# A change to a kernel

A Trainium2 kernel in raw Bass. Each change is traced through the code before it is run; then its result is given, and at the end why.

## The inputs

From the reference program:

~~~python
kernel_name = 'mk_seq_postln_d1_jaxref_r4_1a4246'
~~~

The reference program's inputs, by name, type and shape:

~~~text
L0_attn_hidden_states: float32 [16, 512, 256]
L0_attn_Wq: float32 [256, 256]
L0_attn_Wk: float32 [256, 256]
L0_attn_Wv: float32 [256, 256]
L0_attn_Wb: float32 [4, 256]
L0_attn_qconv_w: float32 [256, 4]
L0_attn_kconv_w: float32 [256, 4]
L0_attn_vconv_w: float32 [256, 4]
L0_attn_fir_short_w: float32 [4, 64, 3]
L0_attn_fir_long_w: float32 [4, 64, 63]
L0_attn_gate_w1: float32 [512, 288]
L0_attn_gate_b1: float32 [512]
L0_attn_gate_w2: float32 [16, 512]
L0_attn_log_temp: float32 [4]
L0_attn_base_bias: float32 [4, 4]
L0_attn_floor_raw: float32 [4, 4]
L0_attn_onorm_w: float32 [64]
L0_attn_Wo: float32 [256, 256]
L0_ffn_router_w: float32 [256, 8]
L0_ffn_router_b: float32 [8]
L0_ffn_we_gate: float32 [8, 256, 256]
L0_ffn_we_up: float32 [8, 256, 256]
L0_ffn_we_down: float32 [8, 256, 256]
~~~

## The kernel

This version passes the check below. Parts that the changes do not touch are left out, as marked.

~~~python
from contextlib import ExitStack
import concourse.bass as bass
from concourse import mybir
F32 = mybir.dt.float32
F32R = mybir.dt.float32r
BF16 = mybir.dt.bfloat16
U32 = mybir.dt.uint32
I32 = mybir.dt.int32
ALU = mybir.AluOpType
ACT = mybir.ActivationFunctionType
AX = mybir.AxisListType
P = 128
BATCH, SEQ, D = 16, 512, 256
HEADS, DH = 4, 64
TOKENS = BATCH * SEQ
TILES = TOKENS // P
TPB = SEQ // P
CH = D // P
PAIRS = BATCH // 2
PT = 2 * TPB
# ... lines 21 to 26 left out
def need(eng, sem, value):
    if isinstance(value, int) and value <= 0:
        return
    eng.wait_ge(sem, value)
# ... lines 31 to 33 left out
        eng.nop(nofuse=True)
# ... lines 35 to 41 left out
def conv_and_fir(nc, t):
    G = BATCH * CH
    HALF = P // 2
    TB, RV, NF, XB, LAG = 8, 4, 3, 4, 4
# ... lines 46 to 53 left out
        def sem(name):
            sems.append(nc.alloc_semaphore(name="A_" + name))
            return sems[-1]
# ... lines 57 to 59 left out
        v_tok = sb("v_tok", [P, 2, TPB, D])
# ... lines 61 to 74 left out
        conv = part(2 * SEQ).rearrange("p (u n) -> p u n", u=2)
# ... lines 76 to 171 left out
                def project(n):
                    s, m = n // CH, n % CH
                    pe.wait_ge(x_in[s % XB], 16 * (s // XB + 1))
                    need(pe, taps, 3 * (n - 1))
                    for c in range(CH):
                        mm = nc.tensor.matmul(ps_x[n % 2][:], wv[:, c, m * P:(m + 1) * P],
                                              x_t[:, s % XB, c, :], start=c == 0, stop=c == CH - 1)
                    mm.then_inc(projected, 1)
# ... lines 180 to 324 left out
LANE = 32
PATHS = 4
HID_CH = GATE_HID // P
BLK = 32
# ... lines 329 to 339 left out
def delta_and_gate(nc, t, keep):
    with ExitStack() as ctx:
# ... lines 342 to 345 left out
        def sem(name):
            return ctx.enter_context(nc.semaphore("B_" + name))
# ... lines 348 to 355 left out
        before = sb("before", [P, P], BF16); ones = sb("ones", [P, P], BF16)
# ... lines 357 to 359 left out
        conv = sb("conv", [P, 2, SEQ]); sq = sb("sq", [P, 2, SEQ])
        kraw = sb("kraw", [P, CH, PTOK]); k_t = sb("k_t", [P, CH, PTOK]); q_t = sb("q_t", [P, CH, PTOK])
        k_tok = sb("k_tok", [P, PT, D])
# ... lines 363 to 365 left out
        a_sb, at_t = area[:, 0], area[:, 1]
        mt = area[:, 2].rearrange("p t h s -> p (t h) s")
        z = sb("z", [P, BLK, BLK]); zt = sb("zt", [P, BLK, BLK])
        xf = sb("xf", [P, UNITS, 2 * BLK])
        s_bd = sb("s_bd", [P, 4, P])
        r_sb = sb("r_sb", [P, 2, HEADS, DH]); u_sb = sb("u_sb", [P, 2, HEADS, DH])
        v_tok = sb("v_tok", [P, PT, D]); delta = sb("delta", [P, PT, D])
# ... lines 373 to 375 left out
        bnst = sb("bn", [P, PT, PATHS, HEADS, 6]); dm = sb("dm", [P, PT, STATS // 2]); gst = sb("gst", [P, PT, 3, STATS])
        st_t = sb("st_t", [3 * STATS, SEQ], F32R)
        lg = sb("lg", [P, UNITS, PATHS]); s32 = sb("s32", [P, UNITS]); r32 = sb("r32", [P, UNITS])
        o_t = sb("o_t", [P, 2, CH, SEQ])
        lbn = sb("lbn", [P, PT, 6]); mv = sb("mv", [P, PT, 2]); rstd = sb("rstd", [P, PT]); shift = sb("shift", [P, PT])
        rl = sb("rl", [P, PT, NEXP]); mx8 = sb("mx8", [P, PT, 8]); mi8 = sb("mi8", [P, PT, 8], U32)
        ef = sb("ef", [P, PT * TOPK]); oh = sb("oh", [P, PT * TOPK, NEXP])
# ... lines 383 to 389 stand in the diff
        squares = sq[:].rearrange("p c (a b) -> p (c a) b", b=D)
        z2 = hid[:].rearrange("p c (a b) -> p (c a) b", b=2 * BLK)
        X = [ps("x0"), ps("x1")]
        B2, B3, B4, B5, SM, TR = (ps(n) for n in ("b2", "b3", "b4", "b5", "small", "turn"))
        w_in = sem("weights_in"); pool_c = sem("pool_const"); dve_c = sem("dve_const"); act_c = sem("act_const")
        xa_in, xg_in = sem("xa_in"), sem("xg_in")
        v_in = sem("v_in")
        sl_in = [sem(f"short_long_in{i}") for i in range(2)]; x_in = [sem(f"x_in{i}") for i in range(2)]
# ... lines 398 to 400 left out
        rooted, rn_ok = sem("norm_rooted"), sem("norm_ok")
        k_turned, k_kept, k_back, kt_kept = sem("k_turned"), sem("k_kept"), sem("k_back"), sem("kt_kept")
        a_mm, a_kept, at_mm, at_kept = sem("a_mm"), sem("a_kept"), sem("at_mm"), sem("at_kept")
        at_masked = sem("at_masked")
# ... lines 405 to 412 stand in the diff
        raw_mm, raw_kept = sem("raw_logits"), sem("raw_logits_kept")
        sm_dve, sm_exp = sem("softmax_dve"), sem("softmax_exp")
        mixp, mix = sem("mix_pool"), [sem(f"mix_dve{i}") for i in range(2)]
        sq_ok, rms_rt = sem("rms_squared"), sem("rms_rooted")
        o_turned, o_kept, wo_mm = sem("o_turned"), sem("o_kept"), sem("wo_mm")
        ln, ln_rt, x1_ok = sem("ln_dve"), sem("ln_rooted"), sem("x1_normed")
        x1_turned, x1_kept, rt_mm = sem("x1_turned"), sem("x1_kept"), sem("router_mm")
        rt, ranked, carried = sem("route_dve"), sem("ranked"), sem("carried")
# ... lines 421 to 425 left out
        POOL_C = 14 + 4 + 6
        SOLVE = 2 * (BLK - 2)
        LN, RT, ST = 8, 13, 10
        tails = (TR, B3)
# ... lines 430 to 432 left out
        with nc.Block() as block:
            @block.sync
            def _(sp):
# ... lines 436 to 448 left out
                def load_xa(p):
                    hold(sp, beta_mm, p)
                    hold(sp, projected, 8 * p)
                    sp.dma_start(xa[:], xd[:, :, bass.ds(p * PTOK, PTOK)]).then_inc(xa_in, 16)
# ... lines 453 to 468 left out
                def load_xg(i, b):
                    hold(sp, gate_mm, 4 * (2 * i + b))
                    sp.dma_start(xg[:], xd[:, :, bass.ds(i * PTOK + b * SEQ, SEQ)]).then_inc(xg_in, 16)
# ... lines 472 to 501 left out
                load_xa(0)
# ... lines 503 to 521 stand in the diff
                    if has_next:
                        load_paths(i + 1)
                step(0, False, True, True)
                with sp.Fori(1, PAIRS - 2) as i:
# ... lines 526 to 535 left out
            def _(pool):
# ... lines 537 to 552 left out
                pool.affine_select(out=before[:], in_=before[:], compare_op=ALU.is_gt, fill=0.0, base=0,
                                   pattern=[[1, P]], channel_multiplier=-1).then_inc(pool_c, 1)
                for h, (op, base, mul) in enumerate(((ALU.is_gt, DH, -1), (ALU.is_ge, -DH, 1))):
                    for g in range(4):
                        one = headsel[:, g, 2 * g + h:2 * g + h + 1]
# ... lines 558 to 567 stand in the diff
                    pool.affine_select(out=z[:], in_=z[:], compare_op=ALU.is_gt, fill=0.0, base=0,
                                       pattern=[[1, BLK], [-1, BLK]], channel_multiplier=0).then_inc(masked, 1)
                    pool.wait_ge(masked, 2 * p + 1)
                    pool.nop(nofuse=True)
                    pool.affine_select(out=z[:], in_=z[:], compare_op=ALU.not_equal, fill=1.0, base=0,
# ... lines 573 to 578 stand in the diff
                                       pattern=[[0, UNITS], [1, P]], channel_multiplier=-1).then_inc(at_masked, 1)
                def mix_pool(i, b):
                    half = 2 * i + b
                    p3 = lambda k: lg[:, 16 * b:16 * b + 16, k:k + 1].to_broadcast([P, 16, DH])
# ... lines 583 to 588 left out
                    pool.wait_ge(mixp, 3 * half + 2)
                    pool.tensor_tensor(sh[:, b], sh[:, b], tmp[:], ALU.add).then_inc(mixp, 1)
                def scatter(i):
                    pool.wait_ge(rt, RT * (i + 1))
                    pool.nop(nofuse=True)
# ... lines 594 to 612 stand in the diff
                step(PAIRS - 1, True, False)
                pool.wait_ge(scattered, 16 * PT * TOPK * (PAIRS - 1))
            @block.tensor
# ... lines 616 to 622 stand in the diff
# ... lines 623 to 634 left out
                def select(p, g):
                    pe.wait_ge(squared, 8 * p + g + 1)
                    for j in range(TPB):
                        i = mm(SM[j * LANE:(j + 1) * LANE, 0:P], headsel[:, g % 4, :], sq[:, g % 2, j * P:(j + 1) * P],
                               start=g % 4 == 0, stop=g % 4 == 3, skip_group_check=True)
                    i.then_inc(selected, 1)
                def turn_norms(p, kq):
                    hold(pe, rooted, 2 * p + kq + 1)
# ... lines 643 to 648 stand in the diff
                                i = mm(SM[j * LANE:(j + 1) * LANE, (2 + b) * P:(3 + b) * P], wb[:, c, :],
                                       xa[:, c, b * SEQ + j * P:b * SEQ + (j + 1) * P], start=c == 0, stop=c == CH - 1,
                                       skip_group_check=True)
                    i.then_inc(beta_mm, 1)
                def turn_betas(p):
                    pe.wait_ge(beta_th, p + 1)
                    for b in range(2):
                        i = nc.tensor.transpose(SM[:, (2 + b) * P:(3 + b) * P], th[:, b * P:(b + 1) * P], ident[:])
                    i.then_inc(beta_turned, 1)
# ... lines 658 to 672 left out
                def at_products(p, jj):
                    for c in range(4):
                        s = slice((2 * jj + c // 2) * P, (2 * jj + c // 2 + 1) * P)
                        for par in range(2):
                            i = mm(quad[2 * (jj % 2) + par][:, c * P:(c + 1) * P], k_t[hp(par), c % 2, s],
                                   q_t[hp(par), c % 2, s], start=True, stop=True)
# ... lines 679 to 685 stand in the diff
                    turn_k(p, 1)
                    turn_norms(p, 0)
                    project(p, 5)
# ... lines 689 to 716 left out
                    for jj in range(4):
                        if jj < 2:
                            pe.wait_ge(a_kept, 8 * p + 6 + 2 * jj)
# ... lines 720 to 726 stand in the diff
                    pe.wait_ge(x_back, 128 * (i + 1))
# ... lines 728 to 764 left out
                    for n_, bank in enumerate((B4, B5, B2, B3)):
                        for u in range(8 * n_, 8 * n_ + 8):
                            w = mm(bank[0:64, (u % 8) * 64:(u % 8 + 1) * 64], xf[0:64, u, :], z2[0:64, u, :],
                                   start=True, stop=True)
# ... lines 769 to 830 stand in the diff
# ... lines 831 to 855 left out
                def turn_logits(i, b, has_prev, has_next):
# ... lines 857 to 859 left out
                    if has_prev and b == 0:
                        pe.wait_ge(rt, RT * (i - 1) + 8)
                    hold(pe, raw_kept, half + 1)
                    for j in range(TPB):
                        o = 128 + (b * TPB + j) * 16
# ... lines 865 to 871 stand in the diff
                            if b:
                                pe.wait_ge(o_kept, 4 * i + m + 1)
                            for j in range(TPB):
                                w = nc.tensor.transpose(tails[m][:, j * P:(j + 1) * P], lo[:, b, j, m * P:(m + 1) * P], ident[:])
                            w.then_inc(o_turned, 1)
                def project_out(i, b):
# ... lines 878 to 908 left out
                def rank(i):
# ... lines 910 to 912 left out
                    mm(SM[:, at:end], before[:], m_bf[:].rearrange("p t e -> p (t e)"), start=True, stop=False,
                       skip_group_check=True)
                    for j in range(PT - 1):
                        mm(SM[:, at + NEXP * (j + 1):end].rearrange("p (t e) -> p t e", e=NEXP), ones[:],
                           m_bf[:, j:j + 1, :].to_broadcast([P, PT - 1 - j, NEXP]), start=False, stop=False,
                           skip_group_check=True)
# ... lines 919 to 936 stand in the diff
# ... lines 937 to 940 left out
                    for b in range(2):
# ... lines 942 to 954 stand in the diff
# ... lines 955 to 960 left out
            def _(act):
# ... lines 962 to 969 left out
                def group_a(p, g):
                    gg = g % 4
# ... lines 972 to 977 stand in the diff
                    b, m = gg // CH, gg % CH
                    dst = (kraw if g < 4 else q_t)[:, m, b * SEQ:(b + 1) * SEQ]
# ... lines 980 to 987 stand in the diff
                    need(act, selected, 8 * p + g - 1)
                    A(sq[:, g % 2], dst, ACT.Square).then_inc(squared, 1)
                def root_squares(p, kq):
                    act.wait_ge(selected, 8 * p + 4 * kq + 4)
                    if kq:
                        act.wait_ge(norms_turned, 2 * p + 1)
                    else:
                        need(act, norms_turned, 2 * p)
                    A(nr[:], SM[:, 0:P], ACT.Sqrt, bias=eps6[:, 0:1]).then_inc(rooted, 1)
                def keep_routes(i):
# ... lines 998 to 1000 left out
                    A(route[:], TR[:, 0:2 * P], ACT.Copy).then_inc(rt_kept, 1)
                def tanh(p):
                    act.wait_ge(beta_mm, p + 1)
                    need(act, beta_turned, p)
# ... lines 1005 to 1012 stand in the diff
                        A(k_t[:, j % CH, (j // CH) * SEQ:(j // CH + 1) * SEQ], (B5, B4)[j % 2][:], ACT.Copy).then_inc(kt_kept, 1)
                    group_b(p, 4)
# ... lines 1015 to 1028 left out
                def merge(i, k):
# ... lines 1030 to 1048 left out
                    else:
# ... lines 1050 to 1071 stand in the diff
                    half = 2 * i + b
                    act.wait_ge(st_turned, half + 1)
                    need(act, gate_mm, 4 * half)
                    A(st_t[:], TR[0:3 * STATS, :], ACT.Copy).then_inc(st_kept, 1)
# ... lines 1076 to 1081 left out
                def rms(i, b):
# ... lines 1083 to 1086 left out
                    A(squares, lo[:, b], ACT.Square).then_inc(sq_ok, 1)
# ... lines 1088 to 1096 stand in the diff
                    rms(i, 0)
                    if has_next:
                        merge(i + 1, 3)
# ... lines 1100 to 1111 stand in the diff
                def apply_norm(i):
# ... lines 1113 to 1117 left out
                def keep_x1(i, b):
                    act.wait_ge(wo_mm, 4 * (i + 1))
# ... lines 1120 to 1134 stand in the diff
                    else:
# ... lines 1136 to 1146 stand in the diff
                    keep_x1(PAIRS - 1, b)
                keep_routes(PAIRS - 1)
            @block.vector
            def _(dve):
# ... lines 1151 to 1161 left out
                V.tensor_scalar(floor16[:], floor16[:], 0.05, None, ALU.mult).then_inc(dve_c, 1)
                V.tensor_scalar(itemp[:], itemp[:], 1e-4, None, ALU.add).then_inc(dve_c, 1)
                dve.wait_ge(dve_c, 7)
                V.reciprocal(itemp[:], itemp[:]).then_inc(dve_c, 1)
# ... lines 1166 to 1172 stand in the diff
                    gg = g % 4
                    dve.wait_ge(tap3, 8 * p + g + 1)
                    for k in range(1, TAPS):
                        need(dve, taps, 24 * p + 3 * g + k - 1)
                        V.scalar_tensor_tensor(conv[:, g % 2, k:], X[g % 2][:, :SEQ - k],
                                               cw[:, g // 4, gg % CH, 3 - k:4 - k], conv[:, g % 2, k:],
                                               ALU.mult, ALU.add).then_inc(taps, 1)
# ... lines 1180 to 1192 left out
                def stage1b(p, last=None, first=False):
# ... lines 1194 to 1198 left out
                    tanh = SM[:, 2 * P:4 * P].rearrange("p (t r) -> p t r", r=LANE)[:, :, 0:HEADS]
                    V.tensor_scalar(beta[:], tanh, 0.5, 0.5, ALU.mult, ALU.add).then_inc(beta_ok, 1)
# ... lines 1201 to 1207 stand in the diff
                        jj, par = n_ // 2, n_ % 2
                        ts = slice(2 * jj, 2 * jj + 2)
# ... lines 1210 to 1264 left out
                def bn(s, k):
                    for b in range(2):
                        n_ = b * TPB + s
                        src = (sh[:, b, s], lo[:, b, s], v_tok[:, n_], delta[:, n_])[k]
                        for h in range(HEADS):
                            w = V.bn_stats(bnst[:, n_, (0, 1, 3, 2)[k], h, :], src[:, h * DH:(h + 1) * DH])
                    return w
                def recur(i, has_prev, has_next):
                    vv = v_tok[:].rearrange("p (b t) c -> p b t c", t=TPB)
# ... lines 1274 to 1335 stand in the diff
                    c = ST * i
                    dve.wait_ge(st_dve, c + 1)
                    need(dve, st_turned, 2 * i)
                    V.tensor_tensor(g[:, :, :, 0], f[:, :, :, 1], f[:, :, :, 4], ALU.add).then_inc(st_dve, 1)
                    V.tensor_tensor(dm[:], f[:, :, :, 1], f[:, :, :, 4], ALU.subtract).then_inc(st_dve, 1)
# ... lines 1341 to 1400 left out
                def scale_mix(i, b):
                    r = r32[:, 16 * b:16 * b + 16]
                    dve.wait_ge(rms_rt, 2 * i + b + 1)
                    V.reciprocal(r, s32[:, 16 * b:16 * b + 16]).then_inc(mix[b], 1)
# ... lines 1405 to 1413 stand in the diff
                    weigh(i, 1)
# ... lines 1415 to 1422 left out
                    scale_mix(i, 0)
# ... lines 1424 to 1429 stand in the diff
                    dve.wait_ge(x_in[b], 16 * (i + 1))
                    for j in range(2):
                        dve.wait_ge(wo_mm, 4 * i + 2 * b + j + 1)
                        V.tensor_tensor(x1[:, b, 2 * j:2 * j + 2, 0:D], x1[:, b, 2 * j:2 * j + 2, 0:D],
                                        tails[j][:].rearrange("p (t c) -> p t c", c=D), ALU.add).then_inc(ln, 1)
                def row_stats(i, b):
# ... lines 1436 to 1444 left out
                def scale_norm(i):
                    dve.wait_ge(ln_rt, i + 1)
                    V.reciprocal(rstd[:], rstd[:]).then_inc(ln, 1)
                    dve.wait_ge(ln, LN * i + 7)
                    V.scalar_tensor_tensor(shift[:], mv[:, :, 0], -1.0, rstd[:], ALU.mult, ALU.mult).then_inc(ln, 1)
# ... lines 1450 to 1480 left out
                def place(i):
# ... lines 1482 to 1488 left out
                    dve.wait_ge(rt, c + 9)
                    V.tensor_reduce(slot_f[:], oh[:], AX.X, ALU.add).then_inc(rt, 1)
                    dve.wait_ge(rt, c + 10)
                    dve.nop(nofuse=True)
                    V.tensor_copy(slot_u[:], slot_f[:]).then_inc(rt, 1)
# ... lines 1494 to 1506 stand in the diff
                        solver(i + 1)
                    else:
# ... lines 1509 to 1519 stand in the diff
                    row_stats(end, b)
                scale_norm(end)
# ... lines 1522 to 1533 left out
        def sem(name):
            return ctx.enter_context(nc.semaphore("C_" + name))
# ... lines 1536 to 1565 left out
        w_in, pool_c, idx, counted = keep["experts_in"], sem("pool_const"), sem("tables"), sem("counted")
# ... lines 1567 to 1742 left out
                def step(j, u):
                    if not isinstance(j, int) or j + 1 < NMOE:
                        keep_x(j + 1, 1 - u)
                    if not isinstance(j, int) or j > 1:
                        keep_a(j - 2, u)
                    silu(j, u)
                    if not isinstance(j, int) or j > 1:
                        keep_y(j - 2, u)
# ... lines 1751 to 1870 left out
                def step(j, k):
                    if not isinstance(j, int) or j + 1 < NMOE:
                        low_x(j + 1, (k + 1) % 2)
                    if not isinstance(j, int) or j > 1:
                        low_a(j - 2, k % 2)
                    gated(j, k % 2)
                    place(j - 1, (k + 3) % 4)
# ... lines 1878 to 1921 left out
def post_norm_layer(nc, t):
# ... lines 1923 to 1930 left out
    with ExitStack() as ctx:
# ... lines 1932 to 1936 left out
        keep = {
            "area": area, "wgu": wgu, "wg": wgu[:, :, :, 0:D], "wu": wgu[:, :, :, D:GU], "wd": wd,
            "experts_in": ctx.enter_context(nc.semaphore("experts_in")),
# ... lines 1940 to 1979 left out
~~~

## The check

Each version is built for the chip and then run in the instruction-level simulator with its race detector on. The run must end, and the outputs must be finite and agree with the reference within bounds. A version can fail by a data race, a semaphore race, a deadlock, NaN or inf, wrong values, a read of memory that it has not written, or a refusal by the build. The simulator fills memory that was never written with NaN and refuses most reads of bytes that still belong to an earlier tile.

## Change 1, to the kernel above

~~~diff
--- before.py
+++ after.py
@@ -383,7 +383,7 @@
         m_bf = sb("m_bf", [P, PT, NEXP], BF16); m_sum = sb("m_sum", [P, NEXP])
         tok2 = sb("tok2", [P, PT]); slot_f = sb("slot_f", [P, PT * TOPK])
         rk = sb("rk", [P, PT, NEXP])
-        z1 = conv[:].rearrange("p c (a b) -> p (c a) b", b=BLK)
+        z1 = z
         tmp = kraw[:, 0, :].rearrange("p (t c) -> p t c", c=D)
         raw_logits = conv
         w1_in = hid[0:3 * STATS, 0, 0:GATE_HID]
@@ -405,8 +405,8 @@
         a_out, z_in, masked, solve, zt_ok = sem("a_out"), sem("z_in"), sem("z_masked"), sem("solve"), sem("zt_ok")
         x_out, xt_out, x_back = sem("x_out"), sem("xt_out"), sem("x_back")
         m_pe, m_dve, m_act = sem("merge_pe"), sem("merge_dve"), sem("merge_act")
-        s_zero, r_p, r_q, r_r1, r_r, r_u, r_ub = (sem(n) for n in (
-            "s_zero", "rec_p", "rec_q", "rec_r1", "rec_r", "rec_u", "rec_ub"))
+        r_p, r_q, r_r1, r_r, r_u, r_ub = (sem(n) for n in (
+            "rec_p", "rec_q", "rec_r1", "rec_r", "rec_u", "rec_ub"))
         r_sx, r_s, r_o, r_out = sem("rec_sx"), sem("rec_s"), sem("rec_o"), sem("rec_out")
         st_dve, st_turned, st_kept = sem("stats_dve"), sem("stats_turned"), sem("stats_kept")
         gate_mm, gelu_ok, logit_mm = sem("gate_mm"), sem("gelu_ok"), sem("logit_mm")
@@ -503,19 +503,19 @@
                 load_v(0)
                 load_paths(0)
                 solve_dmas(0)
+                load_xa(1)
                 solved_dmas(0)
-                load_xa(1)
                 def step(i, has_prev, has_next, has_after):
                     load_xg(i, 0)
                     if has_prev:
                         store_x1(i - 1)
                     if has_next:
                         solve_dmas(i + 1)
-                    load_xg(i, 1)
-                    if has_next:
-                        solved_dmas(i + 1)
                     if has_after:
                         load_xa(i + 2)
+                    load_xg(i, 1)
+                    if has_next:
+                        solved_dmas(i + 1)
                     if has_next:
                         load_v(i + 1)
                     load_x1(i)
@@ -558,10 +558,6 @@
                         pool.affine_select(out=one, in_=one, compare_op=op, fill=0.0, base=base, pattern=[[0, 1]],
                                            channel_multiplier=mul).then_inc(pool_c, 1)
                 pool.memset(m_acc[:], 0.0).then_inc(pool_c, 1)
-                def zero_state(p):
-                    need(pool, r_q, 4 * p)
-                    pool.nop(nofuse=True)
-                    pool.memset(s_bd[:], 0.0).then_inc(s_zero, 1)
                 def mask_blocks(p):
                     pool.wait_ge(z_in, 64 * (p + 1))
                     pool.nop(nofuse=True)
@@ -573,6 +569,7 @@
                                        pattern=[[1, BLK], [-1, BLK]], channel_multiplier=0).then_inc(masked, 1)
                 def mask_at(p):
                     pool.wait_ge(at_kept, 8 * (p + 1))
+                    pool.wait_ge(x_back, 128 * (p + 1))
                     pool.nop(nofuse=True)
                     flat = at_t.rearrange("p t h s -> p (t h) s")
                     pool.affine_select(out=flat, in_=flat, compare_op=ALU.is_ge, fill=0.0, base=0,
@@ -594,19 +591,19 @@
                     dispatch(pool, t, x1, slot_u, scattered)
                 pool.memset(mt[:], 0.0).then_inc(pool_c, 1)
                 pool.memset(xf[:], 0.0).then_inc(pool_c, 1)
-                zero_state(0)
-                pool.wait_ge(pool_c, POOL_C + 2)
+                pool.memset(s_bd[:], 0.0).then_inc(pool_c, 1)
+                pool.wait_ge(pool_c, POOL_C + 3)
                 mask_blocks(0)
                 mask_at(0)
                 def step(i, has_prev, has_next):
                     if has_next:
-                        zero_state(i + 1)
                         mask_blocks(i + 1)
-                        mask_at(i + 1)
                     if has_prev:
                         scatter(i - 1)
-                    for b in range(2):
-                        mix_pool(i, b)
+                    mix_pool(i, 0)
+                    if has_next:
+                        mask_at(i + 1)
+                    mix_pool(i, 1)
                 step(0, False, True)
                 with pool.Fori(1, PAIRS - 1) as i:
                     step(i, True, True)
@@ -616,7 +613,7 @@
             def _(pe):
                 mm = nc.tensor.matmul
                 pe.wait_ge(w_in, 16 * 19)
-                pe.wait_ge(pool_c, POOL_C + 2)
+                pe.wait_ge(pool_c, POOL_C + 3)
                 pe.wait_ge(dve_c, 10)
                 def project(p, g):
                     gg = g % 4
@@ -643,6 +640,8 @@
                     nc.tensor.transpose(SM[:, P:2 * P], nr[:], ident[:]).then_inc(norms_turned, 1)
                 def betas(p):
                     need(pe, beta_ok, 2 * p)
+                    if not isinstance(p, int) or p > 1:
+                        pe.wait_ge(sm_dve, 11 * (p - 2) + 1)
                     for b in range(2):
                         for c in range(CH):
                             for j in range(TPB):
@@ -679,7 +678,6 @@
                             if c == 3:
                                 i.then_inc(at_mm, 1)
                 def stage1b(p, last=None):
-                    select(p, 3)
                     if last is not None:
                         pe.wait_ge(x1_kept, 4 * (last + 1))
                     turn_k(p, 0)
@@ -720,7 +718,8 @@
                         else:
                             pe.wait_ge(at_kept, 8 * p + 2 * (jj - 1))
                         at_products(p, jj)
-                    turn_norms(p, 1)
+                        if jj == 1:
+                            turn_norms(p, 1)
                     if last is not None:
                         rank(last)
                 def merges(i):
@@ -769,62 +768,69 @@
                         w.then_inc(m_pe, 1)
                     pe.wait_ge(m_dve, 9 * (i + 1))
                     pe.wait_ge(m_act, 9 * (i + 1))
+                def solve_rows(i, s):
+                    pe.wait_ge(r_r, 4 * i + s + 1)
+                    for c in range(8):
+                        b, h = c // 4, c % 4
+                        w = mm(B2[:, c * DH:(c + 1) * DH], mt[:, (b * TPB + s) * HEADS + h, :], r_sb[:, b, h, :],
+                               start=True, stop=True)
+                    w.then_inc(r_u, 1)
+                def from_state(i, s):
+                    pe.wait_ge(r_s, 6 * i + 2 * s)
+                    for c in range(4):
+                        b, m = c // 2, c % 2
+                        tl = slice((b * TPB + s) * P, (b * TPB + s + 1) * P)
+                        w = mm(B2[:, c * P:(c + 1) * P], k_t[:, m, tl], s_bd[:, c, :], start=True, stop=True)
+                    w.then_inc(r_p, 1)
+                    pe.wait_ge(r_out, 4 * i + s)
+                    for c in range(4):
+                        b, m = c // 2, c % 2
+                        tl = slice((b * TPB + s) * P, (b * TPB + s + 1) * P)
+                        w = mm(B4[:, c * P:(c + 1) * P], q_t[:, m, tl], s_bd[:, c, :], start=c == 0, stop=False,
+                               skip_group_check=True)
+                    w.then_inc(r_q, 1)
+                def to_state(i, s):
+                    pe.wait_ge(r_ub, 4 * i + s + 1)
+                    for c in range(4):
+                        b, m = c // 2, c % 2
+                        w = mm(B5[:, c * P:(c + 1) * P], k_tok[:, b * TPB + s, m * P:(m + 1) * P],
+                               u_sb[:, b, 2 * m:2 * m + 2, :], start=True, stop=True)
+                    w.then_inc(r_sx, 1)
+                def within(i, s):
+                    pe.wait_ge(r_ub, 4 * i + s + 1)
+                    if s == 0:
+                        pe.wait_ge(at_masked, i + 1)
+                    for c in range(8):
+                        b, h = c // 4, c % 4
+                        w = mm(B4[:, c * DH:(c + 1) * DH], at_t[:, b * TPB + s, h, :], u_sb[:, b, h, :],
+                               start=s == 0 and c == 0, stop=c == 7, skip_group_check=True)
+                    w.then_inc(r_o, 1)
                 def recur(i, has_prev, has_next):
-                    pe.wait_ge(s_zero, i + 1)
-                    for s in range(TPB):
-                        if s:
-                            pe.wait_ge(r_s, 6 * i + 2 * s)
-                        for c in range(4):
-                            b, m = c // 2, c % 2
-                            tl = slice((b * TPB + s) * P, (b * TPB + s + 1) * P)
-                            w = mm(B2[:, c * P:(c + 1) * P], k_t[:, m, tl], s_bd[:, c, :], start=True, stop=True)
-                        w.then_inc(r_p, 1)
-                        if s:
-                            pe.wait_ge(r_out, 4 * i + s)
-                        for c in range(4):
-                            b, m = c // 2, c % 2
-                            tl = slice((b * TPB + s) * P, (b * TPB + s + 1) * P)
-                            w = mm(B4[:, c * P:(c + 1) * P], q_t[:, m, tl], s_bd[:, c, :], start=c == 0, stop=False,
-                                   skip_group_check=True)
-                        w.then_inc(r_q, 1)
+                    if has_next:
+                        turn_betas(i + 1)
+                    to_state(i, 0)
+                    if has_next:
+                        project(i + 1, 1)
+                    within(i, 0)
+                    if has_prev:
+                        project_out(i - 1, 0)
+                        project_out(i - 1, 1)
+                    for s in range(1, TPB):
+                        from_state(i, s)
                         if has_next:
-                            project(i + 1, s)
-                            if s == 0:
-                                betas(i + 1)
-                            if s == 1:
-                                turn_betas(i + 1)
-                            if s:
-                                select(i + 1, s - 1)
-                        if has_prev and s == 0:
-                            project_out(i - 1, 0)
+                            project(i + 1, s + 1)
                         if has_prev and s == 3:
                             turn_x1(i - 1, 0)
-                        pe.wait_ge(r_r, 4 * i + s + 1)
-                        for c in range(8):
-                            b, h = c // 4, c % 4
-                            w = mm(B2[:, c * DH:(c + 1) * DH], mt[:, (b * TPB + s) * HEADS + h, :], r_sb[:, b, h, :],
-                                   start=True, stop=True)
-                        w.then_inc(r_u, 1)
+                        solve_rows(i, s)
+                        if has_next:
+                            select(i + 1, s - 1)
+                        if s < TPB - 1:
+                            to_state(i, s)
+                        elif has_next:
+                            select(i + 1, 3)
                         if has_prev and s == 3:
                             turn_x1(i - 1, 1)
-                        if has_next and s == 3:
-                            project(i + 1, 4)
-                        if s == 0:
-                            pe.wait_ge(at_masked, i + 1)
-                        pe.wait_ge(r_ub, 4 * i + s + 1)
-                        if s < TPB - 1:
-                            for c in range(4):
-                                b, m = c // 2, c % 2
-                                w = mm(B5[:, c * P:(c + 1) * P], k_tok[:, b * TPB + s, m * P:(m + 1) * P],
-                                       u_sb[:, b, 2 * m:2 * m + 2, :], start=True, stop=True)
-                            w.then_inc(r_sx, 1)
-                        for c in range(8):
-                            b, h = c // 4, c % 4
-                            w = mm(B4[:, c * DH:(c + 1) * DH], at_t[:, b * TPB + s, h, :], u_sb[:, b, h, :],
-                                   start=False, stop=c == 7, skip_group_check=True)
-                        w.then_inc(r_o, 1)
-                        if has_prev and s == 0:
-                            project_out(i - 1, 1)
+                        within(i, s)
                 def gate(i, b, has_next):
                     half = 2 * i + b
                     pe.wait_ge(st_dve, ST * (i + 1))
@@ -865,7 +871,6 @@
                         w = mm(SM[:, o:o + 16], raw_logits[:, b, j * P:(j + 1) * P], sel[:], start=True, stop=True)
                     w.then_inc(logit_mm, 1)
                 def turn_mix(i):
-                    need(pe, rt, RT * i)
                     for b in range(2):
                         pe.wait_ge(mix[b], 7 * (i + 1))
                         for m in range(CH):
@@ -919,18 +924,23 @@
                     mm(SM[:, at:end].rearrange("p (t e) -> p t e", e=NEXP), ones[:],
                        m_acc[:].unsqueeze(1).to_broadcast([P, PT, NEXP]), start=False, stop=True,
                        skip_group_check=True).then_inc(ranked, 1)
-                for g in range(4):
+                project(0, 0)
+                betas(0)
+                turn_betas(0)
+                for g in range(1, 5):
                     project(0, g)
-                    if g == 0:
-                        betas(0)
-                    if g == 1:
-                        turn_betas(0)
-                    if g:
-                        select(0, g - 1)
-                project(0, 4)
+                    if g > 1:
+                        select(0, g - 2)
+                select(0, 3)
                 stage1b(0)
-                merges(0)
                 def step(i, has_prev, has_next):
+                    if has_next:
+                        project(i + 1, 0)
+                        betas(i + 1)
+                    merges(i)
+                    solve_rows(i, 0)
+                    if has_prev:
+                        turn_mix(i - 1)
                     recur(i, has_prev, has_next)
                     if has_next:
                         stage1b(i + 1, i - 1 if has_prev else None)
@@ -942,13 +952,11 @@
                         gate(i, b, has_next)
                     for b in range(2):
                         turn_logits(i, b, has_prev, has_next)
-                    if has_next:
-                        merges(i + 1)
-                    turn_mix(i)
                 step(0, False, True)
                 with pe.Fori(1, PAIRS - 1) as i:
                     step(i, True, True)
                 step(PAIRS - 1, True, False)
+                turn_mix(PAIRS - 1)
                 end = PAIRS - 1
                 for b in range(2):
                     project_out(end, b)
@@ -972,6 +980,8 @@
                     act.wait_ge(projected, 8 * p + g + 1)
                     need(act, raw, 8 * p + g - 1)
                     need(act, squared, 8 * p + g - 1)
+                    if g == 0:
+                        need(act, logit_mm, 2 * (p - 1))
                     A(conv[:, g % 2], X[g % 2][:], ACT.Copy, scale=cw[:, g // 4, gg % CH, 3:4]).then_inc(tap3, 1)
                 def group_b(p, g):
                     gg = g % 4
@@ -980,8 +990,9 @@
                     act.wait_ge(taps, 24 * p + 3 * (g + 1))
                     if g == 0:
                         need(act, k_turned, 4 * p)
+                        need(act, mixp, 6 * (p - 1))
                     if g == 4:
-                        need(act, r_q, 4 * p)
+                        need(act, r_q, 3 * p)
                         need(act, at_mm, 8 * p)
                     A(dst, conv[:, g % 2], ACT.Silu).then_inc(raw, 1)
                     act.wait_ge(raw, 8 * p + g + 1)
@@ -1005,8 +1016,6 @@
                     need(act, rt_turned, p - 2)
                     A(th[:], SM[:, 2 * P:4 * P], ACT.Tanh, scale=0.5).then_inc(beta_th, 1)
                 def stage1b(p, last=None):
-                    root_squares(p, 0)
-                    group_a(p, 4)
                     group_a(p, 5)
                     for j in range(4):
                         act.wait_ge(k_back, 4 * p + j + 1)
@@ -1050,22 +1059,39 @@
                         cp(mt[0:64, 8:16, 64:128], c2(B5[0:64, :]))
                         act.wait_ge(m_pe, 14 * i + 14)
                         cp(mt[0:64, 24:32, 64:128], c2(B3[0:64, :]))
+                def keep_u(i, s):
+                    act.wait_ge(r_u, 4 * i + s + 1)
+                    A(u_sb[:].rearrange("p b h d -> p (b h d)"), B2[:], ACT.Copy).then_inc(r_ub, 1)
+                def keep_o(i):
+                    for k in range(4):
+                        b, m = k // 2, k % 2
+                        act.wait_ge(o_turned, 4 * i + k + 1)
+                        if k == 0:
+                            need(act, rt_mm, i)
+                        A(o_t[:, b, m, :], tails[m][:], ACT.Copy).then_inc(o_kept, 1)
                 def recur(i, has_prev, has_next):
-                    for s in range(TPB):
+                    if has_next:
+                        tanh(i + 1)
+                    keep_u(i, 0)
+                    if has_prev:
+                        keep_o(i - 1)
+                    if has_next:
+                        group_b(i + 1, 0)
+                    for s in range(1, TPB):
                         if has_next:
                             group_a(i + 1, s)
-                        if has_next and s == 0:
-                            tanh(i + 1)
+                            group_b(i + 1, s)
                         if has_prev and s == 2:
                             root_norm(i - 1)
+                        if has_next and s == 3:
+                            group_a(i + 1, 4)
                         if has_prev and s == 3:
                             keep_x1(i - 1, 0)
-                        act.wait_ge(r_u, 4 * i + s + 1)
-                        A(u_sb[:].rearrange("p b h d -> p (b h d)"), B2[:], ACT.Copy).then_inc(r_ub, 1)
-                        if has_next:
-                            group_b(i + 1, s)
+                        keep_u(i, s)
                         if has_prev and s == 2:
                             apply_norm(i - 1)
+                        if has_next and s == 3:
+                            root_squares(i + 1, 0)
                         if has_prev and s == 3:
                             keep_x1(i - 1, 1)
                 def gate(i, b):
@@ -1088,9 +1114,11 @@
                     act.wait_ge(mix[b], 7 * i + 5)
                     A(s32[:, 16 * b:16 * b + 16], s32[:, 16 * b:16 * b + 16], ACT.Sqrt, bias=eps5[:, 0:1],
                       scale=1.0 / DH).then_inc(rms_rt, 1)
-                def merge_and_mix(i, has_next):
+                def merge_and_mix(i, has_next, has_after):
                     act.wait_ge(sm_dve, 11 * i + 4)
                     A(lg[:], lg[:], ACT.Exp).then_inc(sm_exp, 1)
+                    if has_after:
+                        group_a(i + 2, 0)
                     if has_next:
                         for k in range(3):
                             merge(i + 1, k)
@@ -1100,12 +1128,6 @@
                     rms(i, 1)
                     if has_next:
                         merge(i + 1, 4)
-                    for k in range(4):
-                        b, m = k // 2, k % 2
-                        act.wait_ge(o_turned, 4 * i + k + 1)
-                        if k == 0:
-                            need(act, rt_mm, i)
-                        A(o_t[:, b, m, :], tails[m][:], ACT.Copy).then_inc(o_kept, 1)
                 def root_norm(i):
                     act.wait_ge(ln, LN * i + 6)
                     A(rstd[:], mv[:, :, 1], ACT.Sqrt, bias=eps5[:, 0:1]).then_inc(ln_rt, 1)
@@ -1120,15 +1142,17 @@
                     for m in range(CH):
                         act.wait_ge(x1_turned, 4 * i + 2 * b + m + 1)
                         A(o_t[:, b, m, :], tails[m][:], ACT.Copy).then_inc(x1_kept, 1)
+                group_a(0, 0)
+                tanh(0)
                 for g in range(4):
-                    group_a(0, g)
-                    if g == 0:
-                        tanh(0)
+                    group_a(0, g + 1)
                     group_b(0, g)
+                root_squares(0, 0)
                 stage1b(0)
+                group_a(1, 0)
                 for k in range(5):
                     merge(0, k)
-                def step(i, has_prev, has_next):
+                def step(i, has_prev, has_next, has_after):
                     recur(i, has_prev, has_next)
                     if has_next:
                         stage1b(i + 1, i - 1 if has_prev else None)
@@ -1136,11 +1160,13 @@
                         keep_routes(i - 1)
                     for b in range(2):
                         gate(i, b)
-                    merge_and_mix(i, has_next)
-                step(0, False, True)
-                with act.Fori(1, PAIRS - 1) as i:
-                    step(i, True, True)
-                step(PAIRS - 1, True, False)
+                    merge_and_mix(i, has_next, has_after)
+                step(0, False, True, True)
+                with act.Fori(1, PAIRS - 2) as i:
+                    step(i, True, True, True)
+                step(PAIRS - 2, True, True, False)
+                step(PAIRS - 1, True, False, False)
+                keep_o(PAIRS - 1)
                 root_norm(PAIRS - 1)
                 apply_norm(PAIRS - 1)
                 for b in range(2):
@@ -1166,7 +1192,7 @@
                 dve.wait_ge(w1_high, 1)
                 low = slice(2 * STATS, 3 * STATS)
                 V.tensor_tensor(w1s[low, :], w1_in[low], w1s[low, :], ALU.subtract).then_inc(dve_c, 1)
-                dve.wait_ge(pool_c, POOL_C + 2)
+                dve.wait_ge(pool_c, POOL_C + 3)
                 V.tensor_reduce(sel[:], ident[:].rearrange("p (c k) -> p k c", k=LANE)[:, 0:16, :], AX.X,
                                 ALU.add).then_inc(dve_c, 1)
                 def taps_of(p, g):
@@ -1201,7 +1227,6 @@
                     V.tensor_scalar(nbeta[:], tanh, -0.5, -0.5, ALU.mult, ALU.add).then_inc(beta_ok, 1)
                     keep_k(p, 2)
                     keep_k(p, 3)
-                    taps_of(p, 4)
                     taps_of(p, 5)
                     dve.wait_ge(beta_ok, 2 * (p + 1))
                     for n_ in range(PT):
@@ -1274,62 +1299,77 @@
                     bb = beta[:].rearrange("p (b t) h -> p b t h", t=TPB)
                     qn = rn[:, 1].rearrange("p (b t h) -> p b t h", t=TPB, h=HEADS)
                     dl = delta[:].rearrange("p (b t) c -> p b t c", t=TPB)
-                    dve.wait_ge(v_in, 16 * (i + 1))
                     dve.wait_ge(rn_ok, 2 * (i + 1))
-                    for s in range(TPB):
-                        dve.wait_ge(r_p, 4 * i + s + 1)
+                    def residual(s):
+                        dve.wait_ge(r_p, 3 * i + s)
                         V.tensor_tensor(r_sb[:].rearrange("p b h d -> p b (h d)"), vv[:, :, s, :],
                                         B2[:].rearrange("p (b c) -> p b c", b=2), ALU.subtract).then_inc(r_r1, 1)
-                        dve.wait_ge(r_r1, 4 * i + s + 1)
+                        dve.wait_ge(r_r1, 3 * i + s)
                         V.tensor_tensor(r_sb[:], r_sb[:], bb[:, :, s, :].unsqueeze(3).to_broadcast([P, 2, HEADS, DH]),
                                         ALU.mult).then_inc(r_r, 1)
-                        if has_next:
-                            taps_of(i + 1, s)
-                        if s == 0:
-                            if has_prev:
-                                add_out(i - 1, 0)
-                                row_stats(i - 1, 0)
-                            for q in range(TPB):
-                                bn(q, 2)
-                        if s == 1 and has_prev:
-                            add_out(i - 1, 1)
-                            row_stats(i - 1, 1)
-                        if s == 2:
-                            if has_prev:
-                                scale_norm(i - 1)
-                            bn(0, 1)
-                            dve.wait_ge(r_out, 4 * i + 2)
-                            bn(1, 3)
-                        if s == 3:
-                            bn(1, 1)
-                            dve.wait_ge(r_out, 4 * i + 3)
-                            bn(2, 3)
-                            for q in (2, 3):
-                                bn(q, 0)
-                                bn(q, 1)
-                        if s < TPB - 1:
-                            dve.wait_ge(r_sx, 3 * i + s + 1)
-                            dve.wait_ge(r_q, 4 * i + s + 1)
-                            for q in range(2):
-                                hs = slice(q * DH, (q + 1) * DH)
-                                V.tensor_tensor(s_bd[hs, :, hs], s_bd[hs, :, hs],
-                                                B5[hs, :].rearrange("p (c d) -> p c d", d=P)[:, :, hs],
-                                                ALU.add).then_inc(r_s, 1)
-                        if s == 1:
-                            for b in range(2):
-                                dve.wait_ge(sl_in[b], 16 * (1 + 2 * HEADS) * (i + 1))
-                            bn(0, 0)
-                        if s == 2:
-                            bn(1, 0)
+                    def state(s):
+                        dve.wait_ge(r_sx, 3 * i + s + 1)
+                        if s:
+                            dve.wait_ge(r_q, 3 * i + s)
+                        for q in range(2):
+                            hs = slice(q * DH, (q + 1) * DH)
+                            new = B5[hs, :].rearrange("p (c d) -> p c d", d=P)[:, :, hs]
+                            if s:
+                                w = V.tensor_tensor(s_bd[hs, :, hs], s_bd[hs, :, hs], new, ALU.add)
+                            else:
+                                w = V.tensor_copy(s_bd[hs, :, hs], new)
+                            w.then_inc(r_s, 1)
+                    def output(s):
                         dve.wait_ge(r_o, 4 * i + s + 1)
                         V.tensor_tensor(dl[:, :, s, :].rearrange("p b (h d) -> p b h d", d=DH),
                                         B4[:].rearrange("p (b h d) -> p b h d", h=HEADS, d=DH),
                                         qn[:, :, s, :].unsqueeze(3).to_broadcast([P, 2, HEADS, DH]),
                                         ALU.mult).then_inc(r_out, 1)
-                        if s == 0 or s == 3:
-                            dve.wait_ge(r_out, 4 * i + s + 1)
-                            w = bn(s, 3)
-                    w.then_inc(st_dve, 1)
+                    for q in range(TPB):
+                        bn(q, 2)
+                    state(0)
+                    if has_next:
+                        taps_of(i + 1, 1)
+                    output(0)
+                    if has_prev:
+                        add_out(i - 1, 0)
+                        row_stats(i - 1, 0)
+                    dve.wait_ge(r_out, 4 * i + 1)
+                    bn(0, 3)
+                    residual(1)
+                    if has_next:
+                        taps_of(i + 1, 2)
+                    if has_prev:
+                        add_out(i - 1, 1)
+                        row_stats(i - 1, 1)
+                    state(1)
+                    for b in range(2):
+                        dve.wait_ge(sl_in[b], 16 * (1 + 2 * HEADS) * (i + 1))
+                    bn(0, 0)
+                    output(1)
+                    residual(2)
+                    if has_next:
+                        taps_of(i + 1, 3)
+                    if has_prev:
+                        scale_norm(i - 1)
+                    bn(0, 1)
+                    dve.wait_ge(r_out, 4 * i + 2)
+                    bn(1, 3)
+                    state(2)
+                    bn(1, 0)
+                    output(2)
+                    residual(3)
+                    if has_next:
+                        taps_of(i + 1, 4)
+                    bn(1, 1)
+                    dve.wait_ge(r_out, 4 * i + 3)
+                    bn(2, 3)
+                    for q in (2, 3):
+                        bn(q, 0)
+                        bn(q, 1)
+                    output(3)
+                    dve.wait_ge(r_out, 4 * i + 4)
+                    bn(3, 3).then_inc(st_dve, 1)
                 def stats(i):
                     f = bnst[:].rearrange("p t k h s -> p t (k h) s")
                     g = gst[:, :, 1].rearrange("p t (a s) -> p t a s", s=2)
@@ -1405,9 +1445,17 @@
                     dve.wait_ge(mix[b], 7 * i + 6)
                     V.tensor_tensor(v3(lo[:, b]), v3(lo[:, b]), r.unsqueeze(2).to_broadcast([P, 16, DH]),
                                     ALU.mult).then_inc(mix[b], 1)
-                def merge_and_mix(i, has_next):
+                def first_rows(i):
+                    bb = beta[:].rearrange("p (b t) h -> p b t h", t=TPB)
+                    vv = v_tok[:].rearrange("p (b t) (h d) -> p b t h d", t=TPB, d=DH)
+                    dve.wait_ge(v_in, 16 * (i + 1))
+                    V.tensor_tensor(r_sb[:], vv[:, :, 0], bb[:, :, 0, :].unsqueeze(3).to_broadcast([P, 2, HEADS, DH]),
+                                    ALU.mult).then_inc(r_r, 1)
+                def merge_and_mix(i, has_next, has_after):
                     softmax(i)
                     weigh(i, 0)
+                    if has_after:
+                        taps_of(i + 2, 0)
                     if has_next:
                         merge(i + 1, 0)
                     add_two(i, 0)
@@ -1424,6 +1472,7 @@
                     add_pool(i, 1)
                     sum_squares(i, 1)
                     if has_next:
+                        first_rows(i + 1)
                         merge(i + 1, 4)
                     scale_mix(i, 1)
                 def add_out(i, b):
@@ -1494,13 +1543,15 @@
                     V.tensor_reduce(m_sum[:], m_bf[:].rearrange("p t e -> p e t"), AX.X, ALU.add).then_inc(rt, 1)
                     dve.wait_ge(rt, c + 12)
                     V.tensor_tensor(m_acc[:], m_acc[:], m_sum[:], ALU.add).then_inc(rt, 1)
-                for g in range(4):
+                for g in range(5):
                     taps_of(0, g)
                 stage1b(0, first=True)
                 solver(0)
+                taps_of(1, 0)
+                first_rows(0)
                 for k in range(5):
                     merge(0, k)
-                def step(i, has_prev, has_next):
+                def step(i, has_prev, has_next, has_after):
                     recur(i, has_prev, has_next)
                     if has_next:
                         stage1b(i + 1, i - 1 if has_prev else None)
@@ -1509,11 +1560,12 @@
                         choose(i - 1)
                         stats(i)
                         place(i - 1)
-                    merge_and_mix(i, has_next)
-                step(0, False, True)
-                with dve.Fori(1, PAIRS - 1) as i:
-                    step(i, True, True)
-                step(PAIRS - 1, True, False)
+                    merge_and_mix(i, has_next, has_after)
+                step(0, False, True, True)
+                with dve.Fori(1, PAIRS - 2) as i:
+                    step(i, True, True, True)
+                step(PAIRS - 2, True, True, False)
+                step(PAIRS - 1, True, False, False)
                 end = PAIRS - 1
                 for b in range(2):
                     add_out(end, b)
~~~

### Trace

**Step 1. The diff by hunk.**
- `z1` becomes the tensor `z`, [128,32,32], in place of a view of `conv` regrouped to the same shape.
- `s_zero` goes.
- SP: `load_xa(1)` moves ahead of `solved_dmas(0)`, and `load_xa(i + 2)` ahead of `load_xg(i, 1)`.
- Pool: `s_bd` is zeroed once under `pool_c` (count `POOL_C + 3`); `mask_at` also waits `x_back` and moves between the two `mix_pool` calls.
- PE: `betas` gains an `sm_dve` wait; `select(p, 3)` and `turn_norms(p, 1)` move; `recur` is split into helpers (B2, B4, B5; `r_p`, `r_q` now 3 per pair); `turn_mix` loses its `rt` wait and moves a step later; `merges(i)` opens step i.
- ACT: `group_a` g == 0 waits `logit_mm`, `group_b` waits `mixp` and `r_q` 3p; `recur` is reordered; `keep_o` moves into it; `group_a(i + 2, 0)` runs early.
- DVE: `recur` is unrolled, `first_rows` added, `taps_of` calls moved, loops peeled to `PAIRS - 2`.

**Step 2. Does `s_bd` keep zeros off its diagonal blocks?** `state(0)` does `V.tensor_copy(s_bd[hs, :, hs], new)` and later ones add into the same blocks. Nothing printed writes the other blocks after `pool.memset(s_bd[:], 0.0)`. PE and DVE both wait `POOL_C + 3`. The overwrite in pair i+1 comes after `r_sx`, which PE gives after its last `from_state` of pair i, and matmuls complete in program order. Closed.

**Step 3. Recurrence counts.** Per pair, `r_r` gets 1 from `first_rows` and 3 from `residual`, so `r_r >= 4 * i + s + 1` fits. `r_p` and `r_q` get 3: `residual(s)` waits 3i+s, and `state(s)` for s = 1, 2 waits 3i+s. `r_s` gets 6, `r_sx` 3, `r_out` 4. At i = 1, s = 1, `from_state` waits `r_s` 8 (6 + 2) and `r_out` 5 (4 + 1). All are met by the printed increments.

**Step 4. B4 accumulation at s = 0.** `within` uses `start=s == 0 and c == 0`, which clears the written bits of the bank; columns c > 0 then overwrite. For s > 0, `from_state` writes all 512 columns first and `within` adds. Per the Trainium skill's PSUM page this gives the intended sums.

**Step 5. Is `u_sb` overwritten under a reader?** `keep_u(i, s)` waits `r_u`, raised by `solve_rows(i, s)`, which PE runs after `within(i, s-1)`. `r_sb` in `first_rows(i + 1)` follows the DVE wait on `r_o` 4i+4, raised after `solve_rows(i, 3)`. Both are ordered.

**Step 6. Early use of `conv`.** `group_a(i + 2, 0)` writes `conv[:, 0]` while `raw_logits` of pair i may live there. `need(act, logit_mm, 2 * (p - 1))` with p = i+2 requires 2(i+1), both halves of pair i. `kraw` against `tmp`: `need(act, mixp, 6 * (p - 1))` with p = i+1 covers pair i-1. Closed. The bodies that use `z1` are left out.

**Step 7. Pair 0 of `recur`, by hand (no previous pair).** ACT: `tanh(1)`, `keep_u(0,0)`, `group_b(1,0)`, `group_a(1,1)`, `group_b(1,1)`, `keep_u(0,1)`, `group_a(1,2)`, `group_b(1,2)`, `keep_u(0,2)`, `group_a(1,3)`. DVE: `state(0)`, `taps_of(1,1)`, `output(0)`, `residual(1)`, `taps_of(1,2)`, `state(1)`, `output(1)`, `residual(2)`, `taps_of(1,3)`. `keep_u(0,2)` needs only `solve_rows(0,2)`, hence `residual(2)`, which stands before `taps_of(1,3)`. This pair proceeds.

**Step 8. Pair 1, with both previous and next.** PE runs `turn_mix(0)` before `recur`. Its b = 1 part waits `o_kept`, given by `keep_o(0)`, which ACT reaches after `tanh(2)` and `keep_u(1,0)`. Those need `betas(2)` and `solve_rows(1,0)`, both earlier on PE. Then `project_out(0,0)` and `(0,1)` feed `add_out(0,0)` and `add_out(0,1)`. DVE reaches the second after `taps_of(2,2)`, whose `group_a(2,2)` follows `keep_u(1,1)`. That needs `residual(1)`, which is earlier on DVE. `root_norm(0)` waits `ln` 6, given by 4 from `add_out` and 2 from `row_stats`. No cycle to here.

**Step 9. Does the third tap group of pair 1 close?** ACT issues, for s = 2: `group_a(2,2)`, `group_b(2,2)`, `root_norm(0)`, `keep_u(1,2)`, then `if has_prev and s == 2: apply_norm(i - 1)`. Only the s = 3 trip then issues `group_a(2,3)`.
DVE issues `residual(2)`, then `if has_next: taps_of(i + 1, 3)`, then `if has_prev: scale_norm(i - 1)`.
`taps_of(2,3)` begins with `dve.wait_ge(tap3, 8 * p + g + 1)`, that is 8·2+3+1 = 20. The twentieth `tap3` increment is the one in `group_a(2,3)`, behind `apply_norm(0)` on ACT.
`scale_norm(0)` gives `ln` its values 7 and 8: the reciprocal of `rstd` and then `shift`. It is behind `taps_of(2,3)` on DVE.

**Step 10. What does `apply_norm` wait for?** Its body is left out. It applies the norm on ACT, and its evident operands are `rstd` and `shift`, finished only by `scale_norm` (`LN` = 8 counts: 4 + 2 + 2). A correct body of the passing kernel must wait for those increments, as nothing printed just before it on ACT does. Then `apply_norm(0)` waits for `scale_norm(0)`, which waits behind `taps_of(2,3)`, which waits for `group_a(2,3)`, which stands behind `apply_norm(0)`. The VectorE and ScalarE queues are strict FIFO, so neither can step past.

**Step 11. Was this pairing safe before?** The old DVE did `taps_of(i + 1, 2)` at s = 2 before `scale_norm`, and the old ACT issued `group_a(i + 1, 2)` at the top of the same trip, ahead of `apply_norm`. The change advances DVE's tap groups by one relative to ACT's; only groups 0 and 4 were advanced on ACT as well, group 4 inside s = 3. Group 3 was not.

**Step 12. Remaining places.** `betas(i + 1)` for p > 1 waits for the first `sm_dve` of pair p-2; what that operation reads is left out. `mask_at(i + 1)` waits `x_back`, whose DMAs do not depend on `mix_pool(i, 1)` in the printed lines. The `load_v` hold is left out.

**Step 13. Weighing.** The cycle at pair 1 stands on every schedule, since it is made of program order on two FIFO queues and two waits. It does depend on the unseen wait in `apply_norm`, which the data flow demands. No race found in the printed lines precedes it. The forecast is a deadlock: ACT in `apply_norm(0)` and DVE in `taps_of(2, 3)`.

Verdict before the run: it deadlocks (chance of passing: 8 in 100).

### Result

The version failed with a data race.

~~~text
PsumBankConflict: PSUM bank conflict (core 0): PE WRITE(B_ps_small) and the earlier DVE READ(B_ps_small) both use PSUM bank 6, partitions 0-31, and nothing orders them: the earlier instruction is DVE instruction #251 and engine PE is only synchronized with DVE instructions through #250.
Prior Instruction I-6577 : DVE Reciprocal wait:S[B_norms_turned]>=2 out=[dt.float32@B_rn_set+32:[[64, 128], [4, 4], [16, 2], [1, 4]]] in=[dt.float32@B_ps_small_set+128:[[512, 128], [32, 4], [1, 8]]]  update:S[B_norm_ok]++1
Current Instruction I-3389 :  PE Matmult wait:S[B_beta_ok]>=2 out=[dt.float32@B_ps_small_set+256:[[512, 32], [1, 128]]] in=[dt.float32@B_xa_set:[[2048, 128], [1, 128]], dt.float32@B_wb_set:[[64, 128], [1, 32]]] start_tensor_calc=True stop_tensor_calc=False tile_size=(128, 32) tile_position=(0, 0) 
~~~

## Trying a fix

The PE matmul waits `beta_ok` >= 2, so it is in `betas(1)`, writing `SM` from column 256. The DVE `Reciprocal` #251 waits `norms_turned` >= 2 and reads `SM` from column 128 for pair 0. Both use bank 6. The change puts `betas(i + 1)` ahead of `merges(i)`, whose `m_dve` waits stood before it. Its `beta_ok` wait ends before the reciprocal, and the new `sm_dve` wait starts only at p = 2. `betas` must wait for two `rn_ok` increments per earlier pair; waiting there keeps its early place. Steps 9 to 11 show a separate likely deadlock: `taps_of(2, 3)` precedes `scale_norm(0)`, while ACT's `group_a(2, 3)` follows `apply_norm(0)`. Putting `scale_norm` first on DVE breaks that cycle.

~~~diff
--- before.py
+++ after.py
@@ -641,4 +641,5 @@
                 def betas(p):
                     need(pe, beta_ok, 2 * p)
+                    need(pe, rn_ok, 2 * p)
                     if not isinstance(p, int) or p > 1:
                         pe.wait_ge(sm_dve, 11 * (p - 2) + 1)
@@ -1349,8 +1350,8 @@
                     output(1)
                     residual(2)
-                    if has_next:
-                        taps_of(i + 1, 3)
                     if has_prev:
                         scale_norm(i - 1)
+                    if has_next:
+                        taps_of(i + 1, 3)
                     bn(0, 1)
                     dve.wait_ge(r_out, 4 * i + 2)
~~~

`rn_ok` reaches 2 from the named reciprocal, and its transpose `turn_norms(0, 1)` stands before `betas(1)` on PE, so the wait orders the bank and should end. `scale_norm(0)` needs `root_norm(0)`, which ACT issues before `keep_u(1, 2)` and which needs only earlier DVE work, so the swap closes no new cycle. Counts stay unchanged. The risk is a further hidden fault, in the left-out solver with `z1 = z` or in another use of `SM`. Chance of passing: 66 in 100.

The patched version passed the check.

The run confirms the patch as a whole: the bank conflict is gone and no deadlock follows. It was not run on a chip. The `rn_ok` wait cures the fault and gives up only PE's freedom to start `betas(1)`, and what stands behind it on PE, before pair 0's norms are read. The swap was not tested alone, and its need rests on the left-out body of `apply_norm`. It delays `taps_of(i + 1, 3)` behind `scale_norm`; issuing `group_a(i + 1, 3)` before `apply_norm` on ACT is another way.

## Why change 1 failed

The conflict counts by bank and quadrant, so columns that do not overlap still need an order between the two engines. The Trainium skill's PSUM page says that a TensorE write and a VectorE access to one bank and quadrant at once raise `PSUM_COLLISION` and that reads can return wrong data, even for disjoint columns. The kernel's result on a chip can therefore be wrong if the two overlap.

Before the change, `merges(0)` stood ahead of `recur(0)` and its betas. Its closing `pe.wait_ge(m_dve, 9 * (i + 1))` is met by DVE's merges, which follow `stage1b(0)`, so it likely supplied the order.

The second point is a rule of program order. Where two in-order queues wait for each other, at least one must issue what the other needs before its own wait.

The trace in hindsight. The forecast named the wrong fault. Step 12 is where the race was missed: it looked at `betas` only through the `sm_dve` wait "for p > 1" and stopped at what that operation reads. No step asked what orders `betas(1)` on the bank `SM`. Step 1 had recorded that "`merges(i)` opens step i", but the printed order `project(i + 1, 0)`, `betas(i + 1)`, `merges(i)` moves the `m_dve` wait behind the write. Step 13's "No race found in the printed lines precedes it" rested on that gap.

The deadlock of steps 9 to 11 is likely real but was never run: the failing version stopped in pair 0's step, and the cycle starts at pair 1. The patched version does not have it, since `scale_norm(i - 1)` stands ahead of `taps_of(i + 1, 3)` on DVE. Its pass therefore neither proves nor refutes that forecast.

To carry over. When a PE write to a shared PSUM bank is moved ahead of a block that ends in waits, list every other engine's last access to any column of that bank in the quadrants that the write touches, and find the remaining wait that covers it, especially for the first trip that a new guard skips.
